# Causal transformer layer: rotary attention, then a block-rounded gated feed-forward

A Trainium2 kernel in Tile, and a series of changes to it. Each change is traced through the code, then its result is given.

The kernel normalises each 512-token chunk, projects rotary queries and keys and plain values, and keeps keys and values in SBUF for all later chunks. For each group of four heads, `max_steps` finds every query's maximum over its allowed keys, and a following pass in `value_steps` computes exponentials into `ex` tiles on the scalar engine and weighs the values on the PE into `av`. Output projection and feed-forward run per 128-token tile, as side steps or, for the last chunk, in a tail, with the feed-forward's weights and activations rounded blockwise by `fp4`. The steps after the opening ones are sorted by a place number, those of the tail by their own, and traced in that order; `in_order` then chains the instructions of PE, DVE, Activation and Pool, so that each of these engines keeps its tracing order. Tile supplies the semaphores and the slots of every pool.

## The inputs

The reference program's inputs, by name, type and shape:

~~~text
L0_attn_x: float32 [2, 2048, 256]
L0_attn_Wq: float32 [256, 256]
L0_attn_bq: float32 [256]
L0_attn_Wk: float32 [256, 256]
L0_attn_bk: float32 [256]
L0_attn_Wv: float32 [256, 256]
L0_attn_bv: float32 [256]
L0_attn_Wo: float32 [256, 256]
L0_attn_bo: float32 [256]
L0_ffn_w_gate: float32 [704, 256]
L0_ffn_w_up: float32 [704, 256]
L0_ffn_w_down: float32 [256, 704]
~~~

## The kernel

This version passes the check below.

~~~python
from contextlib import ExitStack
import concourse.bass as bass
import concourse.tile as tile
from concourse import mybir
from concourse._compat import with_exitstack
from concourse.masks import make_identity
F32 = mybir.dt.float32
F32R = mybir.dt.float32r
BF16 = mybir.dt.bfloat16
I32 = mybir.dt.int32
AF = mybir.ActivationFunctionType
ALU = mybir.AluOpType
AX = mybir.AxisListType
PSUM = bass.MemoryType.PSUM
P = 128
N_HEAD = 16
HD = 16
SLOT = 32
STRIP = 64
GROUP = 4
NG = N_HEAD // GROUP
NDUO = N_HEAD // 2
AUG = HD + 1
ROPE_BASE = 2500
LN_EPS = 1e-5
NEG = -1.0e30
CH = 512
TPC = CH // P
BLOCK = 16
ORDERED = (
    mybir.EngineType.PE,
    mybir.EngineType.DVE,
    mybir.EngineType.Activation,
    mybir.EngineType.Pool,
)
MAGIC = 1.5 * 2.0**22
EXPONENT = 0x7F800000
NUDGE = 1.0 - 1.5 * 2.0**-23
def merged(*lists):
    lists = [x for x in lists if x]
    done = [0] * len(lists)
    out = []
    while any(d < len(x) for d, x in zip(done, lists)):
        i = min(
            (i for i in range(len(lists)) if done[i] < len(lists[i])),
            key=lambda i: (done[i] + 0.5) / len(lists[i]),
        )
        out.append(lists[i][done[i]])
        done[i] += 1
    return out
@with_exitstack
def layer_kernel(
    ctx: ExitStack,
    tc: tile.TileContext,
    x: bass.AP,
    wq: bass.AP,
    bq: bass.AP,
    wk: bass.AP,
    bk: bass.AP,
    wv: bass.AP,
    bv: bass.AP,
    wo: bass.AP,
    bo: bass.AP,
    w_gate: bass.AP,
    w_up: bass.AP,
    w_down: bass.AP,
    rope: bass.AP,
    out: bass.AP,
):
    nc = tc.nc
    B, T, E = x.shape
    I = w_gate.shape[0]
    NT = T // P
    NC = T // CH
    KE = E // P
    KI = -(-I // P)
    IH = I // 2
    NBLK = E // P
    DUOS = NDUO // NBLK
    HEADS = N_HEAD // NBLK
    const = ctx.enter_context(tc.tile_pool(name="const", bufs=1))
    qry = ctx.enter_context(tc.tile_pool(name="qry", bufs=5))
    spill = ctx.enter_context(
        tc.tile_pool(name="spill", bufs=4, space=bass.MemoryType.DRAM)
    )
    att = ctx.enter_context(tc.tile_pool(name="att", bufs=2))
    exps = ctx.enter_context(tc.tile_pool(name="exps", bufs=4))
    pre = ctx.enter_context(tc.tile_pool(name="pre", bufs=1))
    ffn = ctx.enter_context(tc.tile_pool(name="ffn", bufs=2))
    ps_s = ctx.enter_context(tc.tile_pool(name="ps_s", bufs=3, space=PSUM))
    ps_a = ctx.enter_context(tc.tile_pool(name="ps_a", bufs=1, space=PSUM))
    ps_m = ctx.enter_context(tc.tile_pool(name="ps_m", bufs=1, space=PSUM))
    ident = const.tile([P, P], F32, name="ident")
    make_identity(nc, ident)
    def triangle(name, sign):
        full = pre.tile([P, 2, P], F32, tag="xnT", name="tri")
        nc.gpsimd.memset(full, 0.0)
        for strip in range(2):
            part = full[strip * STRIP : (strip + 1) * STRIP]
            nc.gpsimd.affine_select(
                out=part,
                in_=part,
                compare_op=ALU.is_ge,
                fill=NEG,
                base=0,
                pattern=[[-sign * STRIP, 2], [sign, P]],
                channel_multiplier=-sign,
            )
        t = const.tile([P, 2, P], BF16, name=name)
        nc.vector.tensor_copy(t, full)
        return t
    mask_k = triangle("mask_k", -1)
    ahead = const.tile([P, P], F32, name="ahead")
    nc.gpsimd.memset(ahead, 0.0)
    nc.gpsimd.affine_select(
        out=ahead,
        in_=ahead,
        compare_op=ALU.is_ge,
        fill=NEG,
        base=0,
        pattern=[[-1, P]],
        channel_multiplier=1,
    )
    pick = const.tile([P, STRIP], BF16, name="pick")
    for strip in range(2):
        rows = slice(strip * STRIP, (strip + 1) * STRIP)
        nc.vector.tensor_copy(pick[rows], ident[rows, rows])
    less = []
    for d in range(2):
        flat = pre.tile([P, P], F32, tag="cs", name="flat")
        nc.gpsimd.memset(flat, 0.0)
        for h in range(2):
            r = STRIP * h + SLOT * d
            nc.gpsimd.memset(flat[r : r + SLOT], -1.0)
        t = const.tile([P, P], F32R, name=f"less{d}")
        nc.vector.tensor_copy(t, flat)
        less.append(t)
    minus_half = const.tile([P, 1], F32, name="minus_half")
    nc.gpsimd.memset(minus_half, -0.5)
    mslots = const.tile([P, TPC, GROUP, SLOT], F32, name="mslots")
    nc.gpsimd.memset(mslots, 0.0)
    bqk = const.tile([P, 2, 2, NBLK], F32, name="bqk")
    brows = pre.tile([4 * NBLK, P], F32, tag="xn", name="brows", bufs=3)
    for i, vec in enumerate((bq, bk)):
        plain = vec.rearrange("(n o) -> n o", n=NBLK)
        nc.scalar.dma_start(brows[i * NBLK : (i + 1) * NBLK], plain)
        rows = brows[(2 + i) * NBLK : (3 + i) * NBLK]
        for s in range(2):
            nc.scalar.dma_start(
                rows.rearrange("n (h s e) -> n h s e", s=2, e=HD // 2)[:, :, s],
                plain.rearrange("n (h s e) -> n h s e", s=2, e=HD // 2)[:, :, 1 - s],
            )
    bvb = const.tile([P, E], F32, name="bvb")
    bob = const.tile([P, E], F32, name="bob")
    nc.scalar.dma_start(bvb, bv.partition_broadcast(P))
    nc.scalar.dma_start(bob, bo.partition_broadcast(P))
    kTs, vs = {}, {}
    for c in range(NC):
        for blk in range(NBLK):
            kTs[c, blk] = const.tile([P, DUOS, CH], F32R, name=f"kT{c}_{blk}")
            v = const.tile([P, TPC * HEADS * AUG + HD], F32, name=f"v{c}_{blk}")
            vs[c, blk] = v
    wqkT = const.tile([P, KE, 2, 2, E], F32, name="wqkT")
    wvT = const.tile([P, KE, E], F32, name="wvT")
    woT = const.tile([P, KE, E], F32, name="woT")
    wgT = const.tile([P, KE, I], F32, name="wgT")
    wuT = const.tile([P, KE, I], F32, name="wuT")
    wdT = const.tile([P, KI, E], F32, name="wdT")
    def small(cols, name):
        return ps_m.tile([P, CH], F32, tag="pm", name=name)[:, :cols]
    last = {}
    seen = 0
    def in_order():
        nonlocal seen
        made = nc.cur_bb.bb.instructions
        new = []
        for ins in reversed(made):
            if len(new) == len(made) - seen:
                break
            new.append(ins)
        for ins in reversed(new):
            if ins.engine not in ORDERED:
                continue
            if ins.engine in last:
                tc.add_manual_dep(
                    ins,
                    last[ins.engine],
                    mybir.DependencyInfo(
                        mybir.DependencyClass.NoSync, mybir.DependencyReason.DATA
                    ),
                    reason="order of tracing",
                )
            last[ins.engine] = ins.name
        seen = len(made)
    def deviation(pool, src):
        stats = pool.tile([P, 6], F32, tag="stats", name="stats")
        mv = pool.tile([P, 2], F32, tag="mv", name="mv")
        ve = pool.tile([P, 1], F32, tag="ve", name="ve")
        rstd = pool.tile([P, 1], F32, tag="rstd", name="rstd")
        nc.vector.bn_stats(stats, src)
        nc.vector.bn_aggr(mv, stats)
        nc.gpsimd.tensor_scalar(ve, mv[:, 1:2], LN_EPS, 1.0, ALU.add, ALU.mult)
        nc.gpsimd.tensor_tensor(rstd, ve, minus_half, ALU.pow)
        return mv, rstd
    def normed(dst, src, mv, rstd):
        nc.vector.tensor_scalar(dst, src, mv[:, 0:1], rstd, ALU.subtract, ALU.mult)
    def fp4(src, engine=nc.gpsimd, step_of=None):
        r, n = src.shape
        nb = n // BLOCK
        def blocks(t):
            return t.rearrange("p (n k) -> p n k", k=BLOCK)
        def spread(t):
            return t.unsqueeze(2).to_broadcast([r, nb, BLOCK])
        scale = ffn.tile([P, nb], F32, tag=f"scale{n}", name="scale")[:r]
        def scaled():
            inv = ffn.tile([P, nb], F32, tag=f"inv{n}", name="inv")[:r]
            nc.vector.tensor_reduce(
                scale, blocks(src), AX.X, ALU.max, apply_absolute_value=True
            )
            nc.vector.tensor_scalar(scale, scale, 1.0 / 6.0, 1e-12, ALU.mult, ALU.max)
            nc.vector.reciprocal(inv, scale)
            nc.gpsimd.tensor_scalar(inv, inv, NUDGE, 1.0, ALU.mult, ALU.mult)
            engine.tensor_tensor(blocks(src), blocks(src), spread(inv), ALU.mult)
        def rounded():
            if step_of:
                step = step_of("step")[:r, :n]
            else:
                step = ffn.tile([P, I], F32, tag="step", name="step", bufs=1)[:r, :n]
            nc.vector.tensor_scalar(
                step.bitcast(I32), src.bitcast(I32), EXPONENT, None, ALU.bitwise_and
            )
            nc.vector.tensor_scalar(step, step, 1.0, MAGIC, ALU.max, ALU.mult)
            engine.tensor_tensor(src, src, step, ALU.add)
            engine.tensor_tensor(src, src, step, ALU.subtract)
            engine.tensor_tensor(blocks(src), blocks(src), spread(scale), ALU.mult)
        return scaled, rounded
    def load_plain(w, tag, pool=pre):
        raw = pool.tile([P, KE, E], F32, tag=tag, name="wraw")
        nc.sync.dma_start(raw, w.rearrange("(r p) i -> p r i", p=P))
        return raw
    def transpose_plain(raw, put):
        pt = small(KE * E, "ptw").rearrange("p (k r o) -> p k r o", k=KE, r=KE)
        for k in range(KE):
            for r in range(KE):
                nc.tensor.transpose(pt[:, k, r, :], raw[:, r, k * P : (k + 1) * P], ident)
        put(pt.rearrange("p k r o -> p k (r o)"))
    def put_exchanged(i):
        def put(pt):
            nc.scalar.copy(wqkT[:, :, i, 0, :], pt)
            for k in range(KE):
                dst = wqkT[:, k, i, 1, :].rearrange("p (h s e) -> p h s e", s=2, e=HD // 2)
                src = pt[:, k].rearrange("p (h s e) -> p h s e", s=2, e=HD // 2)
                for s in range(2):
                    nc.scalar.copy(dst[:, :, s], src[:, :, 1 - s])
        return put
    def load_rounded(w, row, rows, col, cols, put):
        st = {}
        def load():
            raw = ffn.tile([P, E], F32, tag="xn", name="wr", bufs=2)[:rows, :cols]
            nc.sync.dma_start(raw, w[row : row + rows, col : col + cols])
            st["raw"] = raw
            st["scaled"], st["rounded"] = fp4(raw)
        def turn():
            pt = small(KE * P, "ptr").rearrange("p (k o) -> p k o", k=KE)
            for k in range(0, cols, P):
                n = min(P, cols - k)
                nc.tensor.transpose(
                    pt[:n, k // P, :rows], st["raw"][:, k : k + n], ident[:rows, :rows]
                )
            put(pt)
        return [
            (0, load),
            (3, lambda: st["scaled"]()),
            (2, lambda: st["rounded"]()),
            (4, turn),
        ]
    def weight_items():
        items = []
        for w, wT in ((w_gate, wgT), (w_up, wuT)):
            for row in range(0, I, P):
                rows = min(P, I - row)
                def put(pt, wT=wT, row=row, rows=rows):
                    nc.scalar.copy(wT[:, :, row : row + rows], pt[:, :, :rows])
                items.append(load_rounded(w, row, rows, 0, E, put))
        for row in range(0, E, P):
            for col in range(0, I, E):
                cols = min(E, I - col)
                def put(pt, row=row, col=col, cols=cols):
                    for k in range(0, cols, P):
                        n = min(P, cols - k)
                        nc.scalar.copy(
                            wdT[:n, (col + k) // P, row : row + P], pt[:n, k // P, :]
                        )
                items.append(load_rounded(w_down, row, P, col, cols, put))
        return items
    xnTs, qTs = {}, {}
    def norm_steps(b, c):
        st = {}
        def load(i):
            t = c * TPC + i
            if i == 0:
                xnTs[b, c] = pre.tile([P, KE, CH], F32, tag="xnT", name="xnT")
            st[i] = pre.tile([P, E], F32, tag="xn", name="xin", bufs=3)
            nc.sync.dma_start(st[i], x[b, t * P : (t + 1) * P, :])
        def spread(i):
            st[i] = st[i], *deviation(pre, st[i])
        def norm(i):
            st[i], *by = st[i]
            normed(st[i], st[i], *by)
        def turn(i):
            pt = small(KE * P, "ptx").rearrange("p (k o) -> p k o", k=KE)
            for k in range(KE):
                nc.tensor.transpose(pt[:, k, :], st[i][:, k * P : (k + 1) * P], ident)
            nc.scalar.copy(xnTs[b, c][:, :, i * P : (i + 1) * P], pt)
        steps = []
        for i in range(TPC + 3):
            for what, lag in ((turn, 3), (norm, 2), (spread, 1), (load, 0)):
                if 0 <= i - lag < TPC:
                    steps.append((1, lambda what=what, at=i - lag: what(at)))
        return steps
    def project_steps(b, c, blk):
        cols = slice(blk * P, (blk + 1) * P)
        st = {}
        def begin():
            if b == 0:
                nc.gpsimd.memset(vs[c, blk], 1.0)
            st["cs"] = pre.tile([P, 2, CH], F32, tag="cs", name="cs")
            nc.sync.dma_start(
                st["cs"].rearrange("p s q -> p (s q)"),
                rope[:, c * 2 * CH : (c + 1) * 2 * CH],
            )
        def product(i):
            xnT = xnTs[b, c]
            pj = ps_s.tile([P, 2, CH], F32, tag="ps", name="pj")
            t1 = pre.tile([P, CH], F32, tag="t1", name="t1")
            t2 = pre.tile([P, CH], F32R, tag="t2", name="t2")
            for half in range(2):
                for k in range(KE):
                    nc.tensor.matmul(
                        pj[:, half, :],
                        lhsT=wqkT[:, k, i, half, cols],
                        rhs=xnT[:, k, :],
                        start=(k == 0),
                        stop=(k == KE - 1),
                    )
            for half in range(2):
                nc.vector.scalar_tensor_tensor(
                    (t1, t2.bitcast(F32))[half],
                    pj[:, half, :],
                    bqk[:, half, i, blk : blk + 1],
                    st["cs"][:, half, :],
                    ALU.add,
                    ALU.mult,
                )
            nc.gpsimd.tensor_tensor(t1, t1, t2.bitcast(F32), ALU.add)
            st["turned"] = t1, t2
        def laid_out(i):
            t1, t2 = st["turned"]
            high = pre.tile([P, CH], F32R, tag="high", name="high")
            nc.scalar.copy(high, t1)
            nc.gpsimd.tensor_tensor(t2, t1, high.bitcast(F32), ALU.subtract)
            parts = spill.tile([DUOS, 2, 2, HD, CH], F32, tag="parts", name="parts")
            for part, src in enumerate((high, t2)):
                nc.sync.dma_start(
                    parts[:, :, part].rearrange("d h e q -> (d h) e q"), src.bitcast(F32)
                )
            per = DUOS // 2
            if i == 0:
                for half in range(2):
                    qTs[b, c, 2 * blk + half] = qry.tile(
                        [P, per, CH], F32R, tag="qT", name="qT"
                    )
            for h in range(2):
                for half in range(2):
                    at = STRIP * h + SLOT * half
                    if i == 0:
                        for pair in range(2):
                            nc.sync.dma_start(
                                qTs[b, c, 2 * blk + pair][at : at + SLOT].bitcast(F32),
                                parts[per * pair : per * (pair + 1), h].rearrange(
                                    "d s e q -> (s e) d q"
                                ),
                            )
                    else:
                        src = parts[:, h, half].rearrange("d e q -> e d q")
                        for twice in range(2):
                            to = at + HD * twice
                            nc.sync.dma_start(
                                kTs[c, blk][to : to + HD].bitcast(F32), src
                            )
        def values():
            pv = small(CH, "pv").rearrange("p (i o) -> p i o", i=TPC)
            for i in range(TPC):
                for k in range(KE):
                    nc.tensor.matmul(
                        pv[:, i, :],
                        lhsT=xnTs[b, c][:, k, i * P : (i + 1) * P],
                        rhs=wvT[:, k, cols],
                        start=(k == 0),
                        stop=(k == KE - 1),
                    )
            nc.vector.tensor_tensor(
                vs[c, blk][:, : TPC * HEADS * AUG].rearrange(
                    "p (i h e) -> p i h e", i=TPC, e=AUG
                )[:, :, :, 1:],
                pv.rearrange("p i (h e) -> p i h e", e=HD),
                bvb[:, cols]
                .rearrange("p (h e) -> p h e", e=HD)
                .unsqueeze(1)
                .to_broadcast([P, TPC, HEADS, HD]),
                ALU.add,
            )
        return [
            (0, begin),
            (4, lambda: product(0)),
            (5, lambda: laid_out(0)),
            (4, lambda: product(1)),
            (5, lambda: laid_out(1)),
            (1, values),
        ]
    def strips(t, h, *rest):
        return t[(slice(STRIP * h, STRIP * (h + 1)), *rest)]
    def masked(sc, h, col, mask):
        for half in range(2):
            at = STRIP * half
            nc.tensor.matmul(
                sc[:, h, col + at : col + at + STRIP],
                lhsT=strips(mask, h, half),
                rhs=strips(pick, h),
                start=False,
                stop=(half == 1),
            )
    maxima = {}
    def max_steps(b, c, g):
        steps = []
        st = {}
        def one(i, kc, d):
            qT = qTs[b, c, g]
            kT = kTs[kc, g // 2]
            if "mx" not in st:
                st["mx"] = att.tile([P, TPC, 2, 2], F32, tag="mx", name="mx")
            if (kc, d) == (0, 0):
                st["parts"] = att.tile(
                    [P, 2, 2, NC + 1], F32, tag="parts", name="parts", bufs=3
                )
            duo = 2 * (g % 2) + d
            cols = CH if kc < c else (i + 1) * P
            sc = ps_s.tile([P, 2, CH], F32, tag="ps", name="sc")
            for h in range(2):
                nc.tensor.matmul(
                    sc[:, h, :cols],
                    lhsT=strips(qT, h, d, slice(i * P, (i + 1) * P)),
                    rhs=strips(kT, h, duo, slice(0, cols)),
                    start=True,
                    stop=True,
                )
            parts = st["parts"]
            full = cols if kc < c else cols - P
            if full:
                at = kc if kc < c else NC
                nc.vector.tensor_reduce(
                    parts[:, :, d, at : at + 1], sc[:, :, :full], AX.X, ALU.max
                )
            if kc < c:
                return
            for h in range(2):
                over = st["mx"][:, i, h, d : d + 1] if c == 0 else parts[:, h, d, c : c + 1]
                nc.vector.tensor_tensor_reduce(
                    out=att.tile([P, P], F32, tag="void", name="void", bufs=1),
                    in0=sc[:, h, full:cols],
                    in1=ahead,
                    scale=1.0,
                    scalar=parts[:, h, d, NC : NC + 1] if full else NEG,
                    op0=ALU.add,
                    op1=ALU.max,
                    accum_out=over,
                )
            if c and d:
                nc.vector.tensor_reduce(
                    st["mx"][:, i].rearrange("p h d -> p (h d)"),
                    parts[:, :, :, : c + 1].rearrange("p h d k -> p (h d) k"),
                    AX.X,
                    ALU.max,
                )
        def split():
            mx = st["mx"].rearrange("p i h d -> p i (h d)")
            nc.vector.tensor_copy(mslots[:, :, :, 0].bitcast(F32R), mx)
            nc.vector.tensor_tensor(mslots[:, :, :, 1], mx, mslots[:, :, :, 0], ALU.subtract)
        def turn():
            pt = small(CH, "ptm").rearrange("p (i q) -> p i q", i=TPC)
            for i in range(TPC):
                nc.tensor.transpose(
                    pt[:, i, :], mslots[:, i].rearrange("p s d -> p (s d)"), ident
                )
            mT = att.tile([P, CH], F32R, tag="mT", name="mT")
            nc.scalar.copy(mT, pt.rearrange("p i q -> p (i q)"))
            maxima[b, c, g] = mT
        for i in range(TPC):
            for kc in range(c + 1):
                for d in range(2):
                    steps.append(lambda i=i, kc=kc, d=d: one(i, kc, d))
        return steps, split, turn
    rows = {}
    def value_steps(b, c, g):
        nk = TPC * (c + 1)
        st = {}
        def offset(j):
            return max(0, j - TPC * c) * P
        def score(j, d):
            qT = qTs[b, c, g]
            kT = kTs[j // TPC, g // 2]
            mT = maxima[b, c, g]
            off = offset(j)
            duo = 2 * (g % 2) + d
            sc = ps_s.tile([P, 2, CH], F32, tag="ps", name="sx")
            ex = exps.tile([P, 2, CH], F32, tag="ex", name="ex")
            st[j, d] = ex
            jj = (j % TPC) * P
            for h in range(2):
                nc.tensor.matmul(
                    sc[:, h, off:],
                    lhsT=strips(kT, h, duo, slice(jj, jj + P)),
                    rhs=strips(qT, h, d, slice(off, CH)),
                    start=True,
                    stop=False,
                )
            for h in range(2):
                nc.tensor.matmul(
                    sc[:, h, off:],
                    lhsT=strips(less[d], h),
                    rhs=strips(mT, h, slice(off, CH)),
                    start=False,
                    stop=(j < TPC * c),
                )
            if j >= TPC * c:
                for h in range(2):
                    masked(sc, h, off, mask_k)
            nc.scalar.activation(ex[:, :, off:], sc[:, :, off:], AF.Exp, scale=HD**-0.5)
        def weigh(j):
            if j == 0:
                st["av"] = ps_a.tile([P, CH], F32, tag="av", name="av")
            v = vs[j // TPC, g // 2]
            off = offset(j)
            for d in range(2):
                for h in range(2):
                    s = 2 * d + h
                    at = ((j % TPC) * HEADS + GROUP * (g % 2) + s) * AUG
                    nc.tensor.matmul(
                        st["av"][SLOT * s : SLOT * (s + 1), off:],
                        lhsT=v[:, at : at + SLOT],
                        rhs=st[j, d][:, h, off:],
                        start=(j == 0),
                        stop=(j == nk - 1),
                    )
        def close():
            st["avs"] = att.tile([P, CH], F32, tag="avs", name="avs", bufs=1)
            nc.scalar.copy(st["avs"], st["av"])
        def divide():
            pt = small(CH, "pty").rearrange("p (i s d) -> p i s d", i=TPC, s=GROUP)
            for i in range(TPC):
                nc.tensor.transpose(
                    pt[:, i].rearrange("p s d -> p (s d)"),
                    st["avs"][:, i * P : (i + 1) * P],
                    ident,
                )
            den = att.tile([P, TPC, GROUP, 1], F32, tag="den", name="den")
            nc.vector.reciprocal(den, pt[:, :, :, 0:1])
            if g == 0:
                rows[b, c] = att.tile([P, TPC, E], F32, tag="y", name="y")
            wide = GROUP * HD
            nc.vector.tensor_tensor(
                rows[b, c][:, :, g * wide : (g + 1) * wide].rearrange(
                    "p i (s d) -> p i s d", d=HD
                ),
                pt[:, :, :, 1:AUG],
                den.to_broadcast([P, TPC, GROUP, HD]),
                ALU.mult,
            )
        steps = []
        for j in range(nk):
            for d in range(2):
                steps.append(lambda j=j, d=d: score(j, d))
            if j:
                steps.append(lambda j=j: weigh(j - 1))
        steps.append(lambda: weigh(nk - 1))
        steps.append(close)
        return steps, divide
    def transposed(src, dst):
        n = src.shape[1]
        for k0 in range(0, n, CH):
            pt = small(CH, "pth").rearrange("p (k o) -> p k o", o=P)
            full = min(TPC, (n - k0) // P)
            rest = min(CH, n - k0) - full * P
            for k in range(full + (rest > 0)):
                m = P if k < full else rest
                at = k0 + k * P
                nc.tensor.transpose(pt[:m, k, :], src[:, at : at + m], ident)
            k1 = k0 // P
            nc.scalar.copy(dst[:, k1 : k1 + full, :], pt[:, :full, :])
            if rest:
                nc.scalar.copy(dst[:rest, k1 + full, :], pt[:rest, full, :])
    def ffn_steps(b, c, i, last=False):
        st = {}
        t = c * TPC + i
        own = None
        def token(slot, tag, bufs):
            nonlocal own
            if not last:
                return ffn.tile([P, E], F32, tag=tag, name=tag, bufs=bufs)
            if own is None:
                own = qry.tile([P, TPC, E], F32, tag="qT", name="own")
            return own[:, slot, :]
        def wide(tag):
            if not last:
                return ffn.tile([P, KI * P], F32, tag=tag, name=tag, bufs=1)
            return exps.tile([P, 2 * CH], F32, tag="ex", name=tag)[:, : KI * P]
        def load():
            st["x0"] = token(0, "x0", 1)
            nc.sync.dma_start(st["x0"], x[b, t * P : (t + 1) * P, :])
        def turn_attended():
            nc.gpsimd.tensor_tensor(st["x0"], st["x0"], bob, ALU.add)
            st["yT"] = token(1, "xT", 2).rearrange("p (k o) -> p k o", k=KE)
            transposed(rows[b, c][:, i, :], st["yT"])
        def attended():
            po = small(E, "po")
            for k in range(KE):
                nc.tensor.matmul(
                    po,
                    lhsT=st["yT"][:, k, :],
                    rhs=woT[:, k, :],
                    start=(k == 0),
                    stop=(k == KE - 1),
                )
            st["x1"] = token(2, "x1", 2)
            nc.vector.tensor_tensor(st["x1"], po, st["x0"], ALU.add)
            st["by"] = deviation(ffn, st["x1"])
        def scaled():
            st["xn"] = token(3, "xn", 2)
            normed(st["xn"], st["x1"], *st["by"])
            first, st["rounded"] = fp4(
                st["xn"], step_of=(lambda _: token(0, "x0", 1)) if last else None
            )
            first()
        def turn_normed():
            st["xrT"] = token(1, "xT", 2).rearrange("p (k o) -> p k o", k=KE)
            transposed(st["xn"], st["xrT"])
        def gated(wT, what):
            pg = ps_s.tile([P, 2, CH], F32, tag="ps", name="pg")
            for half in range(2):
                for k in range(KE):
                    nc.tensor.matmul(
                        pg[:, half, :IH],
                        lhsT=st["xrT"][:, k, :],
                        rhs=wT[:, k, half * IH : (half + 1) * IH],
                        start=(k == 0),
                        stop=(k == KE - 1),
                    )
            if what == "gate":
                st["h"] = wide("h")[:, :I].rearrange("p (a n) -> p a n", a=2)
                nc.scalar.activation(st["h"], pg[:, :, :IH], AF.Tanh, scale=0.5)
                nc.vector.scalar_tensor_tensor(
                    st["h"], st["h"], 1.0, pg[:, :, :IH], ALU.add, ALU.mult
                )
            else:
                nc.vector.scalar_tensor_tensor(
                    st["h"], pg[:, :, :IH], 0.5, st["h"], ALU.mult, ALU.mult
                )
        def scaled_gated():
            st["hf"] = st["h"].rearrange("p a n -> p (a n)")
            first, st["rounded"] = fp4(
                st["hf"], nc.vector if last else nc.gpsimd, wide if last else None
            )
            first()
        def turn_gated():
            st["hrT"] = wide("hrT").rearrange("p (k o) -> p k o", k=KI)
            transposed(st["hf"][:, :CH], st["hrT"])
        def turn_rest():
            transposed(st["hf"][:, CH:], st["hrT"][:, TPC:, :])
        def down():
            po = small(E, "pd")
            for k in range(KI):
                n = min(P, I - k * P)
                nc.tensor.matmul(
                    po,
                    lhsT=st["hrT"][:n, k, :],
                    rhs=wdT[:n, k, :],
                    start=(k == 0),
                    stop=(k == KI - 1),
                )
            nc.vector.tensor_tensor(st["x1"], po, st["x1"], ALU.add)
            nc.sync.dma_start(out[b, t * P : (t + 1) * P, :], st["x1"])
        return [
            (0, load),
            (3, turn_attended),
            (1.5, attended),
            (3, scaled),
            (2, lambda: st["rounded"]()),
            (4, turn_normed),
            (1.5, lambda: gated(wgT, "gate")),
            (2, lambda: gated(wuT, "up")),
            (2, scaled_gated),
            (3, lambda: st["rounded"]()),
            (6, turn_gated),
            (1, turn_rest),
            (1.5, down),
        ]
    order = [(b, c) for b in range(B) for c in range(NC)]
    slots = NG * len(order)
    def run(steps):
        for step in steps:
            step()
            in_order()
    def placed(steps, lo, hi):
        lags = [lag for lag, _ in steps]
        lags[0] = 0
        at, out = 0, []
        for lag, step in zip(lags, (step for _, step in steps)):
            at += lag
            out.append((lo + (hi - lo) * at / max(sum(lags), 1), step))
        return out
    place = [0]
    for n in range(slots + 1):
        cost = 0.4 * (order[n // NG][1] + 1) if n < slots else 0
        if n:
            cost += 0.6 * (order[(n - 1) // NG][1] + 1)
        place.append(place[-1] + cost)
    main = []
    left, before, behind, divides = [], [], [], []
    for n in range(slots + 1):
        now, end = [], []
        if n < slots:
            now, split, turn = max_steps(*order[n // NG], n % NG)
            end = [split]
        lead = merged(now[:4], behind)
        late = 8 if n < slots else 0
        values = before[: len(before) - late]
        behind = before[len(before) - late :]
        steps = lead + left + divides[n - 2 : n - 1] * (n > 1)
        steps += merged(now[4:], values) + end
        if n < slots:
            left = [turn]
            before, divide = value_steps(*order[n // NG], n % NG)
            divides.append(divide)
        else:
            steps.append(divides[-1])
        lo, hi = place[n : n + 2]
        main += [(lo + (hi - lo) * i / len(steps), step) for i, step in enumerate(steps)]
    side = []
    done = 0.1
    for m in range(1, NBLK * len(order)):
        k, blk = divmod(m, NBLK)
        at, use = place[2 * m - 2], place[2 * m]
        lo = max(done, at + 0.3 * (place[2 * m - 1] - at))
        hi = use - 0.5
        if blk == 0:
            side += placed(norm_steps(*order[k]), done, lo)
        steps = project_steps(*order[k], blk)
        if order[k][1] == 0 and k:
            free = (place[2 * m - 1] + place[2 * m]) / 2
            side += placed(steps[:4], lo, free - 0.1)
            side += placed(steps[4:], free, free + 0.2)
        else:
            side += placed(steps, lo, hi)
        done = hi
    items = weight_items()
    share = 8.0 / (len(items) + 1)
    for i, steps in enumerate(items):
        side += placed(steps, i * share, (i + 1.9) * share)
    raw_o = []
    side.append((0.2, lambda: raw_o.append(load_plain(wo, "y", att))))
    side.append(
        (1.0, lambda: transpose_plain(raw_o[0], lambda pt: nc.scalar.copy(woT, pt)))
    )
    ready = [(place[NG * k + NG + 1] + place[NG * k + NG + 2]) / 2 for k in range(len(order) - 1)]
    ready[0] = max(ready[0], 8.2)
    end = place[slots]
    at = 0
    for k in range(len(order) - 1):
        lo = max(at, ready[k])
        last_k = NC - 1 if k < NC - 1 else len(order) - 1
        until = ready[last_k] if k < NC - 1 else end
        at = lo + (until - lo) / (last_k - k)
        if NG * k + 10 < slots:
            at = min(at, lo + (place[NG * k + 10] - lo) / 0.85)
        share = (at - lo) / TPC
        for i in range(TPC):
            side += placed(
                ffn_steps(*order[k], i), lo + i * share, lo + (i + 1.25) * share
            )
    rest = [step for _, step in norm_steps(*order[0])]
    run([rest[0]])
    raw_q = load_plain(wq, "t1")
    run(rest[1:3])
    steps = [step for _, step in project_steps(*order[0], 0)]
    raw_k = load_plain(wk, "high")
    run([steps[0]])
    raw_v = load_plain(wv, "t2")
    transpose_plain(raw_q, put_exchanged(0))
    pt = small(4 * NBLK, "ptb")
    nc.tensor.transpose(pt, brows, ident[: 4 * NBLK, : 4 * NBLK])
    nc.scalar.copy(bqk.rearrange("p a b c -> p (a b c)"), pt)
    run(rest[3:])
    transpose_plain(raw_k, put_exchanged(1))
    run([steps[1]])
    transpose_plain(raw_v, lambda pt: nc.scalar.copy(wvT, pt))
    run(steps[2:])
    run(step for _, step in sorted(main + side, key=lambda at: at[0]))
    tail = []
    at = [0, 0, 1.5, 5.5, 8, 11, 12, 14.5, 17.3, 20, 26.7, 27.2, 28.2]
    for i in range(TPC):
        for n, (_, step) in enumerate(ffn_steps(*order[-1], i, True)):
            tail.append((at[n] + i * (3.5 if n < 6 else 9.5), step))
    run(step for _, step in sorted(tail, key=lambda at: at[0]))
def rope_table(t):
    import numpy as np
    half = HD // 2
    theta = np.float32(ROPE_BASE) ** (
        np.float32(-2.0) * np.arange(half, dtype=np.float32) / np.float32(HD)
    )
    theta = np.concatenate([theta, theta]).astype(np.float32)
    angle = np.arange(1, t + 1, dtype=np.float32)[:, None] * theta[None, :]
    sign = np.where(np.arange(HD) < half, -1.0, 1.0).astype(np.float32)
    both = np.stack([np.cos(angle), np.sin(angle) * sign], axis=1).astype(np.float32)
    both = both.reshape(t // CH, CH, 2, HD).transpose(3, 0, 2, 1).reshape(HD, -1)
    return np.ascontiguousarray(np.tile(both, (P // HD, 1)))
_INS = [
    "L0_attn_x",
    "L0_attn_Wq",
    "L0_attn_bq",
    "L0_attn_Wk",
    "L0_attn_bk",
    "L0_attn_Wv",
    "L0_attn_bv",
    "L0_attn_Wo",
    "L0_attn_bo",
    "L0_ffn_w_gate",
    "L0_ffn_w_up",
    "L0_ffn_w_down",
]
def kernel(**inputs):
    import numpy as _np
    import concourse.bacc as _bacc
    import concourse.tile as _tile
    from concourse import mybir as _mybir
    from concourse.bass_utils import run_bass_kernel_spmd as _run
    nc = _bacc.Bacc("TRN2", target_bir_lowering=False, num_devices=1)
    given = {name: _np.ascontiguousarray(inputs[name]) for name in _INS}
    shape = given["L0_attn_x"].shape
    given["rope"] = rope_table(shape[1])
    arrays, args = {}, []
    for name, a in given.items():
        arrays[f"in_{name}_dram"] = a
        args.append(
            nc.dram_tensor(
                f"in_{name}_dram", a.shape, _mybir.dt.from_np(a.dtype), kind="ExternalInput"
            ).ap()
        )
    args.append(
        nc.dram_tensor("out_0_dram", shape, _mybir.dt.float32, kind="ExternalOutput").ap()
    )
    with _tile.TileContext(nc) as tc:
        layer_kernel(tc, *args)
    r = _run(nc, [arrays], core_ids=[0])
    return r.results[0]["out_0_dram"]
~~~

## The check

Each version is built for the chip and then run in the instruction-level simulator with its race detector on. The run must end, and the outputs must be finite and agree with the reference within bounds. A version can fail by a data race (a PSUM bank conflict among them), a semaphore race, a deadlock, NaN or inf, wrong values, a read of memory that it has not written, or a refusal by the build. The simulator fills memory that was never written with NaN and refuses most reads of bytes that still belong to an earlier tile. Tile gives a tile its slot at its first write; tiles of one tag take their slots in the order in which the code first writes them, while other ready work may be reordered; a deadlock over slots is found when the kernel is built.

## Change 1, to the kernel above

~~~diff
--- before.py
+++ after.py
@@ -109,18 +109,8 @@
         t = const.tile([P, 2, P], BF16, name=name)
         nc.vector.tensor_copy(t, full)
         return t
+    mask_q = triangle("mask_q", 1)
     mask_k = triangle("mask_k", -1)
-    ahead = const.tile([P, P], F32, name="ahead")
-    nc.gpsimd.memset(ahead, 0.0)
-    nc.gpsimd.affine_select(
-        out=ahead,
-        in_=ahead,
-        compare_op=ALU.is_ge,
-        fill=NEG,
-        base=0,
-        pattern=[[-1, P]],
-        channel_multiplier=1,
-    )
     pick = const.tile([P, STRIP], BF16, name="pick")
     for strip in range(2):
         rows = slice(strip * STRIP, (strip + 1) * STRIP)
@@ -439,10 +429,8 @@
             kT = kTs[kc, g // 2]
             if "mx" not in st:
                 st["mx"] = att.tile([P, TPC, 2, 2], F32, tag="mx", name="mx")
-            if (kc, d) == (0, 0):
-                st["parts"] = att.tile(
-                    [P, 2, 2, NC + 1], F32, tag="parts", name="parts", bufs=3
-                )
+            if (kc, d) == (0, 0) and c:
+                st["parts"] = att.tile([P, 2, 2, NC], F32, tag="parts", name="parts", bufs=3)
             duo = 2 * (g % 2) + d
             cols = CH if kc < c else (i + 1) * P
             sc = ps_s.tile([P, 2, CH], F32, tag="ps", name="sc")
@@ -452,33 +440,17 @@
                     lhsT=strips(qT, h, d, slice(i * P, (i + 1) * P)),
                     rhs=strips(kT, h, duo, slice(0, cols)),
                     start=True,
-                    stop=True,
-                )
-            parts = st["parts"]
-            full = cols if kc < c else cols - P
-            if full:
-                at = kc if kc < c else NC
-                nc.vector.tensor_reduce(
-                    parts[:, :, d, at : at + 1], sc[:, :, :full], AX.X, ALU.max
-                )
-            if kc < c:
-                return
-            for h in range(2):
-                over = st["mx"][:, i, h, d : d + 1] if c == 0 else parts[:, h, d, c : c + 1]
-                nc.vector.tensor_tensor_reduce(
-                    out=att.tile([P, P], F32, tag="void", name="void", bufs=1),
-                    in0=sc[:, h, full:cols],
-                    in1=ahead,
-                    scale=1.0,
-                    scalar=parts[:, h, d, NC : NC + 1] if full else NEG,
-                    op0=ALU.add,
-                    op1=ALU.max,
-                    accum_out=over,
-                )
-            if c and d:
+                    stop=(kc < c),
+                )
+            if kc == c:
+                for h in range(2):
+                    masked(sc, h, cols - P, mask_q)
+            dst = st["mx"][:, i, :, d : d + 1] if c == 0 else st["parts"][:, :, d, kc : kc + 1]
+            nc.vector.tensor_reduce(dst, sc[:, :, :cols], AX.X, ALU.max)
+            if c and (kc, d) == (c, 1):
                 nc.vector.tensor_reduce(
                     st["mx"][:, i].rearrange("p h d -> p (h d)"),
-                    parts[:, :, :, : c + 1].rearrange("p h d k -> p (h d) k"),
+                    st["parts"][:, :, :, : c + 1].rearrange("p h d k -> p (h d) k"),
                     AX.X,
                     ALU.max,
                 )
@@ -536,7 +508,10 @@
                 for h in range(2):
                     masked(sc, h, off, mask_k)
             nc.scalar.activation(ex[:, :, off:], sc[:, :, off:], AF.Exp, scale=HD**-0.5)
-        def weigh(j):
+        def weigh(*js):
+            for j in js:
+                weigh_one(j)
+        def weigh_one(j):
             if j == 0:
                 st["av"] = ps_a.tile([P, CH], F32, tag="av", name="av")
             v = vs[j // TPC, g // 2]
@@ -577,12 +552,11 @@
                 ALU.mult,
             )
         steps = []
-        for j in range(nk):
-            for d in range(2):
-                steps.append(lambda j=j, d=d: score(j, d))
-            if j:
-                steps.append(lambda j=j: weigh(j - 1))
-        steps.append(lambda: weigh(nk - 1))
+        for n in range(2 * nk):
+            steps.append(lambda n=n: score(n // 2, n % 2))
+            if n % 4 == 0 and n >= 4:
+                steps.append(lambda n=n: weigh(n // 2 - 2, n // 2 - 1))
+        steps.append(lambda: weigh(nk - 2, nk - 1))
         steps.append(close)
         return steps, divide
     def transposed(src, dst):
@@ -811,6 +785,7 @@
         for n, (_, step) in enumerate(ffn_steps(*order[-1], i, True)):
             tail.append((at[n] + i * (3.5 if n < 6 else 9.5), step))
     run(step for _, step in sorted(tail, key=lambda at: at[0]))
+    print("FREE", __import__("concourse.tile").tile.free_sbuf_bytes_per_partition(tc))
 def rope_table(t):
     import numpy as np
     half = HD // 2
~~~

The change masks the maxima's diagonal block on the PE with `mask_q` instead of on the vector engine with `ahead`, makes `weigh` handle two key tiles per step, and prints free SBUF. Two things are to be checked: whether the four `ex` slots let every `score` reach the `weigh` that frees them under the `in_order` edges, and whether every `parts` column reduced into `mx` has been written.

`exps` has `bufs=4`, and each `score` takes one `ex` at its Exp. The first `weigh` stands after the score with n = 4, so a fifth `ex` waits for a slot that only a later traced `weigh` on the PE gives back. `merged` and `sorted(main + side, key=lambda at: at[0])` put other steps into such gaps. The place numbers take no account of slots, and one gap can be traced as `score`, `gated(wgT, "gate")`, `product`, `one`, `weigh`.

`ps_s` has three slots. `sx` holds one until the Exp. `pg` holds one until the gate's `scalar_tensor_tensor`, which reads the output of its Tanh, and `in_order` puts that Tanh behind that Exp. `pj` holds one until its `scalar_tensor_tensor`, which on DVE stands behind the gate's, a reader of the Tanh's output. The matmul of `one` needs a fourth slot and precedes `weigh` on the PE. Exp waits for `weigh`, `weigh` for `one`, `one` for the Exp.

For c above 0 the steps write `parts` columns 0 to c for both d before the reduction over `: c + 1` at `(c, 1)`. That place holds; the circle over `ex` and `ps` does not open.

Verdict: it deadlocks.

Result: the version deadlocked.

~~~text
DeadlockException: Deadlock detected!
Tile xin_3941 (needed by I-3942, InstDMACopy from kernel.py::294) is waiting for a slot of tag 'xn' of pool 'pre' (bufs=3); all of that tag's slots are held by xin_3746, xin_3789, xin_3858.
Tile cs_4068 (needed by I-4069, InstDMACopy from kernel.py::318) is waiting for a slot of tag 'cs' (without tag= or offset=, a tile's tag is its name) of pool 'pre' (bufs=1); all of that tag's slots are held by cs_2978.
Tile x0_4138 (needed by I-4139, InstDMACopy from kernel.py::593) is waiting for a slot of tag 'x0' (without tag= or offset=, a tile's tag is its name) of pool 'ffn' (bufs=1); all of that tag's slots are held by x0_3631.
[cut]
~~~

## Change 2, to the kernel above

~~~diff
--- before.py
+++ after.py
@@ -109,18 +109,8 @@
         t = const.tile([P, 2, P], BF16, name=name)
         nc.vector.tensor_copy(t, full)
         return t
+    mask_q = triangle("mask_q", 1)
     mask_k = triangle("mask_k", -1)
-    ahead = const.tile([P, P], F32, name="ahead")
-    nc.gpsimd.memset(ahead, 0.0)
-    nc.gpsimd.affine_select(
-        out=ahead,
-        in_=ahead,
-        compare_op=ALU.is_ge,
-        fill=NEG,
-        base=0,
-        pattern=[[-1, P]],
-        channel_multiplier=1,
-    )
     pick = const.tile([P, STRIP], BF16, name="pick")
     for strip in range(2):
         rows = slice(strip * STRIP, (strip + 1) * STRIP)
@@ -439,10 +429,8 @@
             kT = kTs[kc, g // 2]
             if "mx" not in st:
                 st["mx"] = att.tile([P, TPC, 2, 2], F32, tag="mx", name="mx")
-            if (kc, d) == (0, 0):
-                st["parts"] = att.tile(
-                    [P, 2, 2, NC + 1], F32, tag="parts", name="parts", bufs=3
-                )
+            if (kc, d) == (0, 0) and c:
+                st["parts"] = att.tile([P, 2, 2, NC], F32, tag="parts", name="parts", bufs=3)
             duo = 2 * (g % 2) + d
             cols = CH if kc < c else (i + 1) * P
             sc = ps_s.tile([P, 2, CH], F32, tag="ps", name="sc")
@@ -452,33 +440,17 @@
                     lhsT=strips(qT, h, d, slice(i * P, (i + 1) * P)),
                     rhs=strips(kT, h, duo, slice(0, cols)),
                     start=True,
-                    stop=True,
-                )
-            parts = st["parts"]
-            full = cols if kc < c else cols - P
-            if full:
-                at = kc if kc < c else NC
-                nc.vector.tensor_reduce(
-                    parts[:, :, d, at : at + 1], sc[:, :, :full], AX.X, ALU.max
-                )
-            if kc < c:
-                return
-            for h in range(2):
-                over = st["mx"][:, i, h, d : d + 1] if c == 0 else parts[:, h, d, c : c + 1]
-                nc.vector.tensor_tensor_reduce(
-                    out=att.tile([P, P], F32, tag="void", name="void", bufs=1),
-                    in0=sc[:, h, full:cols],
-                    in1=ahead,
-                    scale=1.0,
-                    scalar=parts[:, h, d, NC : NC + 1] if full else NEG,
-                    op0=ALU.add,
-                    op1=ALU.max,
-                    accum_out=over,
-                )
-            if c and d:
+                    stop=(kc < c),
+                )
+            if kc == c:
+                for h in range(2):
+                    masked(sc, h, cols - P, mask_q)
+            dst = st["mx"][:, i, :, d : d + 1] if c == 0 else st["parts"][:, :, d, kc : kc + 1]
+            nc.vector.tensor_reduce(dst, sc[:, :, :cols], AX.X, ALU.max)
+            if c and (kc, d) == (c, 1):
                 nc.vector.tensor_reduce(
                     st["mx"][:, i].rearrange("p h d -> p (h d)"),
-                    parts[:, :, :, : c + 1].rearrange("p h d k -> p (h d) k"),
+                    st["parts"][:, :, :, : c + 1].rearrange("p h d k -> p (h d) k"),
                     AX.X,
                     ALU.max,
                 )
~~~

The change replaces the vector-engine `tensor_tensor_reduce` with `ahead` by PE matmuls that add `mask_q` to the diagonal block before one maximum over all columns. Two things are to be checked: whether `masked` with `mask_q` and `pick` adds `NEG` to exactly the keys after each query in `sc`, and whether every column of `parts` and `mx` that is read has been written at each `c`.

`triangle("mask_q", 1)` fills `NEG` where q - p - 64 * half is negative, with p counted inside a 64-partition strip. `masked` multiplies `strips(mask, h, half)` by `strips(pick, h)`, a 64 by 64 identity, so row q of `sc` gains mask entry p at column `cols - P` + 64 * half + p. In `one` the rows are queries and the columns keys. `NEG` therefore lands exactly where the key lies after the query, and 0 elsewhere, the diagonal included.

Each h of `sc` is 512 fp32 values, one 2 KiB bank. The score matmul with `start=True` writes columns 0 to `cols`. The PSUM page of the Trainium skill says that a later matmul without that flag adds where the bit is set, so the mask is added to the scores.

At c = 0, four i, two d and both h write all 16 entries of `mx`. At c above 0, kc runs 0 to c with both d inside; at `(c, 1)` every column of `: c + 1` is written, and the reduction fills `mx[:, i]`. `split` follows all of these.

Verdict: it passes the check.

Result: the version passed the check.

## Change 3, on top of change 2

This one passes the check and is taken as given; later changes start from it.

~~~diff
--- before.py
+++ after.py
@@ -84,7 +84,7 @@
         tc.tile_pool(name="spill", bufs=4, space=bass.MemoryType.DRAM)
     )
     att = ctx.enter_context(tc.tile_pool(name="att", bufs=2))
-    exps = ctx.enter_context(tc.tile_pool(name="exps", bufs=4))
+    exps = ctx.enter_context(tc.tile_pool(name="exps", bufs=5))
     pre = ctx.enter_context(tc.tile_pool(name="pre", bufs=1))
     ffn = ctx.enter_context(tc.tile_pool(name="ffn", bufs=2))
     ps_s = ctx.enter_context(tc.tile_pool(name="ps_s", bufs=3, space=PSUM))
@@ -783,6 +783,7 @@
         for n, (_, step) in enumerate(ffn_steps(*order[-1], i, True)):
             tail.append((at[n] + i * (3.5 if n < 6 else 9.5), step))
     run(step for _, step in sorted(tail, key=lambda at: at[0]))
+    print("FREE", __import__("concourse.tile").tile.free_sbuf_bytes_per_partition(tc))
 def rope_table(t):
     import numpy as np
     half = HD // 2
~~~

## Change 4, on top of change 3

~~~diff
--- before.py
+++ after.py
@@ -508,7 +508,10 @@
                 for h in range(2):
                     masked(sc, h, off, mask_k)
             nc.scalar.activation(ex[:, :, off:], sc[:, :, off:], AF.Exp, scale=HD**-0.5)
-        def weigh(j):
+        def weigh(*js):
+            for j in js:
+                weigh_one(j)
+        def weigh_one(j):
             if j == 0:
                 st["av"] = ps_a.tile([P, CH], F32, tag="av", name="av")
             v = vs[j // TPC, g // 2]
@@ -549,12 +552,11 @@
                 ALU.mult,
             )
         steps = []
-        for j in range(nk):
-            for d in range(2):
-                steps.append(lambda j=j, d=d: score(j, d))
-            if j:
-                steps.append(lambda j=j: weigh(j - 1))
-        steps.append(lambda: weigh(nk - 1))
+        for n in range(2 * nk):
+            steps.append(lambda n=n: score(n // 2, n % 2))
+            if n % 4 == 0 and n >= 4:
+                steps.append(lambda n=n: weigh(n // 2 - 2, n // 2 - 1))
+        steps.append(lambda: weigh(nk - 2, nk - 1))
         steps.append(close)
         return steps, divide
     def transposed(src, dst):
~~~

The change makes `weigh` process two key tiles per step, placed after every fourth `score` from the fifth on, with the last pair before `close`. Two things are to be checked: whether five `ex` slots hold all tiles that are live before a paired `weigh` frees them, and whether every `j` is weighed exactly once, after both its scores, when the `late` split divides the shorter step list.

The version it starts from has `bufs=5` on `exps`. Scores 4m to 4m + 3 are released by the `weigh` traced right after score 4m + 4 in the list, so five `ex` are live there. Score 4m + 5 takes the slot of score 4m, and score 4m + 8 that of 4m + 3; both slots come back through a `weigh` traced earlier. The last pair leaves four tiles, weighed before `close`, and the next group's scores follow `lead`, which holds that `close`. Every wait for an `ex` slot points backwards in the order that `in_order` keeps.

`nk` is 4(c + 1), so n stops at 8(c + 1) - 1 and the paired steps stand at n = 4, 8, up to 2nk - 4. They cover j = 0 to nk - 3 in twos, and the final call adds nk - 2 and nk - 1. At n = 4m the pair is 2m - 2 and 2m - 1, whose last score is 4m - 1.

The list has 10(c + 1) + 1 steps, 11 at the shortest, so a `late` of 8 leaves three in `values`. `merged` keeps each list's order, and j = 0 with `start` comes first.

Verdict: it passes the check.

Result: the version passed the check.
